# A change to a kernel

A Trainium2 kernel in raw Bass. Each change is traced through the code before it is run; then its result is given, and at the end why.

## The inputs

From the reference program:

~~~python
kernel_name = 'mk_seq_postln_d1_jaxref_r4_fd86f1'
_drawn_inputs = setup_inputs
def setup_inputs(seed: int=0):
    np.random.seed(seed)
    _w = jnp.asarray
    def _L0_attn_setup():
        import math
        import jax, jax.numpy as jnp
        import numpy as np
        N_HEADS = 16
        D_EMBED = 256
        key = jax.random.key(seed)
        ks = jax.random.split(key, 5)
        b, l, d = (2, 512, D_EMBED)
        return {'x': jax.random.normal(ks[0], (b, l, d), dtype=jnp.float32), 'w_in': jax.random.normal(ks[1], (3 * d, d), dtype=jnp.float32) * 0.02, 'b_in': jax.random.normal(ks[2], (3 * d,), dtype=jnp.float32) * 0.02, 'w_out': jax.random.normal(ks[3], (d, d), dtype=jnp.float32) * 0.02, 'b_out': jax.random.normal(ks[4], (d,), dtype=jnp.float32) * 0.02}
    _L0_attn_in = _L0_attn_setup()
    def _L0_ffn_setup():
        import jax, jax.numpy as jnp
        import numpy as np
        N_HEAD = 16
        N_ACTIVE = 4
        D_MODEL = 256
        D_ATTN = 64
        B = 4
        S = 512
        key = jax.random.key(seed)
        ks = jax.random.split(key, 6)
        sc = 1.0 / np.sqrt(D_MODEL).astype(np.float32)
        return {'x': jax.random.normal(ks[0], (B, S, D_MODEL), jnp.float32), 'Wq': jax.random.normal(ks[1], (D_MODEL, N_HEAD * D_ATTN), jnp.float32) * sc, 'bq': jnp.zeros((N_HEAD * D_ATTN,), jnp.float32), 'Wk': jax.random.normal(ks[2], (D_MODEL, N_HEAD * D_ATTN), jnp.float32) * sc, 'bk': jnp.zeros((N_HEAD * D_ATTN,), jnp.float32), 'Wv': jax.random.normal(ks[3], (D_MODEL, N_HEAD * D_ATTN), jnp.float32) * sc, 'bv': jnp.zeros((N_HEAD * D_ATTN,), jnp.float32), 'Wr': jax.random.normal(ks[4], (D_MODEL, N_HEAD), jnp.float32) * sc, 'br': jnp.zeros((N_HEAD,), jnp.float32), 'Wo': jax.random.normal(ks[5], (N_ACTIVE * D_ATTN, D_MODEL), jnp.float32) * (1.0 / np.sqrt(N_ACTIVE * D_ATTN).astype(np.float32)), 'bo': jnp.zeros((D_MODEL,), jnp.float32)}
    _L0_ffn_in = _L0_ffn_setup()
    _d = {'L0_attn_x': _L0_attn_in['x'], 'L0_attn_w_in': _L0_attn_in['w_in'], 'L0_attn_b_in': _L0_attn_in['b_in'], 'L0_attn_w_out': _L0_attn_in['w_out'], 'L0_attn_b_out': _L0_attn_in['b_out'], 'L0_ffn_Wq': _L0_ffn_in['Wq'], 'L0_ffn_bq': _L0_ffn_in['bq'], 'L0_ffn_Wk': _L0_ffn_in['Wk'], 'L0_ffn_bk': _L0_ffn_in['bk'], 'L0_ffn_Wv': _L0_ffn_in['Wv'], 'L0_ffn_bv': _L0_ffn_in['bv'], 'L0_ffn_Wr': _L0_ffn_in['Wr'], 'L0_ffn_br': _L0_ffn_in['br'], 'L0_ffn_Wo': _L0_ffn_in['Wo'], 'L0_ffn_bo': _L0_ffn_in['bo']}
    _x0 = _d['L0_attn_x']
    _d['L0_attn_x'] = jax.random.normal(jax.random.fold_in(jax.random.key(seed), 1), (4, 2048, 256), dtype=_x0.dtype)
    del _x0
    return _d
def setup_inputs(seed=0):
    import zlib
    import numpy as np
    out = dict(_drawn_inputs(seed))
    spreads = {'L0_ffn_bq': (0.0, 0.8),
     'L0_ffn_bk': (0.0, 0.8),
     'L0_ffn_bv': (0.0, 0.1),
     'L0_ffn_br': (0.0, 0.1),
     'L0_ffn_bo': (0.0, 0.1)}
    factors = {'L0_attn_b_in': 5.613}
    for name, (base, spread) in spreads.items():
        noise = np.random.default_rng([zlib.crc32(name.encode()), seed]).standard_normal(out[name].shape)
        drawn = base * np.exp(spread * noise) if base else spread * noise
        out[name] = jnp.asarray(drawn.astype(out[name].dtype))
    for name, factor in factors.items():
        out[name] = (out[name] * factor).astype(out[name].dtype)
    return out
~~~

## The kernel

This version passes the check below. Parts that the changes do not touch are left out, as marked.

~~~python
import concourse.bass as bass
from concourse import mybir
from contextlib import ExitStack
F32 = mybir.dt.float32
BF16 = mybir.dt.bfloat16
U32 = mybir.dt.uint32
I32 = mybir.dt.int32
ALU = mybir.AluOpType
ACT = mybir.ActivationFunctionType
AX = mybir.AxisListType
ds = bass.ds
P = 128
B, L, D = 4, 2048, 256
NT = L // P
KC = D // P
CH = 512
NCH = L // CH
TPC = CH // P
AH, AD = 16, D // 16
GH = P // AD
FH, FD = 4, 64
NR = 16
# ... lines 23 to 30 left out
A_SLOTS = 4
UNITS = 4
CREDIT = A_SLOTS
def schedule(mode):
# ... lines 35 to 39 left out
    if mode == "AF":
        for u in units:
            A = lambda *i: [("A", u, n) for n in i]
            proj = u % UNITS == 0
            F, T = [("F", u, 0), ("F", u, 1)], [("T", u, 0), ("T", u, 1)]
# ... lines 45 to 50 left out
    F = lambda u: [("F", u, 0), ("F", u, 1)] * (u < 2 * UNITS)
    T = lambda u: [("T", u, 0), ("T", u, 1)]
    P = lambda u, i: [("P", u, i)] * (u % UNITS == 0)
# ... lines 54 to 65 left out
def build(nc, x, w_in, b_in, w_out, b_out, wq, bq, wk, bk, wv, bv, wr, br, wo, bo, out):
    ctx = ExitStack()
    with ctx:
        sb = lambda name, shape, dt=F32: ctx.enter_context(nc.sbuf_tensor(name, shape, dt))
        sem = lambda name: ctx.enter_context(nc.semaphore(name))
        ctx.enter_context(nc.allow_non_contiguous_dma(reason="bias columns"))
        x1_dram = nc.dram_tensor("x1_rows", [NT, P, D], F32).ap()
        ident = sb("ident", [P, P])
        w_inT = sb("w_inT", [P, KC, 3 * D])
        w_outT = sb("w_outT", [P, KC, D])
        wo_sb = sb("wo_sb", [P, KC, D])
        wr_sb = sb("wr_sb", [P, KC, NR])
        b_in_rows = sb("b_in_rows", [P, 3 * D])
        b_out_rows = sb("b_out_rows", [P, D])
        bo_rows = sb("bo_rows", [P, D])
        br_row = sb("br_row", [1, NR])
        qk_bias = sb("qk_bias", [P, 4])
        wv_sel = sb("wv_sel", [P, KC, FH * FD])
        bv_sel = sb("bv_sel", [P, FH * FD])
        wqk_sel = sb("wqk_sel", [P, KC, 2, 2 * FD])
        bqk_sel = sb("bqk_sel", [P, 2])
# ... lines 87 to 94 stand in the diff
        shared = sb("shared", [P, 2 * L])
        probs = shared[:, 0:L]
        probsT = shared[:, L:2 * L].rearrange("p (f k) -> p f k", f=HALF)
        y = shared[:, :].rearrange("p (t d) -> p t d", t=NT)
        qk32 = shared[:, 0:L].rearrange("p (s n) -> p s n", s=4)
# ... lines 100 to 112 stand in the diff
        nmax = sb("nmax", [P, HALF, NT, AH])
        esum = sb("esum", [P, HALF, NT, AH])
        att = sb("att", [P, NT, AH])
# ... lines 116 to 118 left out
        mv = sb("mv", [P, NT, 2])
# ... lines 120 to 124 left out
        xsum = sb("xsum", [P, KC])
        route = sb("route", [1, 4 * NR])
        top_i = sb("top_i", [1, 8], U32)
        head_i = sb("head_i", [1, 8], I32)
        ps = ctx.enter_context(nc.psum_tensor("ps", [P, 8, CH], F32))
        O_BANK, FP_BANK = 6, 7
        bank = lambda n: ps[:, n, :]
        bank_rows = lambda n: ps[:, n, :].rearrange("p (t d) -> p t d", d=D)
        const_in = sem("const_in")
        const_made = sem("const_made")
# ... lines 135 to 140 stand in the diff
        q32_ready = sem("q32_ready")
        k32_ready = sem("k32_ready")
        q_split = sem("q_split")
        k_split = sem("k_split")
        stack_in = [sem("stack_in_even"), sem("stack_in_odd")]
        filled = sem("filled")
        min_ready = sem("min_ready")
        fmin_ready = sem("fmin_ready")
        tile_read = sem("tile_read")
        pv_done = sem("pv_done")
        o_rec = sem("o_rec")
        o_read = sem("o_read")
        comb = sem("comb")
        comb_e = sem("comb_e")
        v_ready = sem("v_ready")
        v_read = sem("v_read")
        o1_ready = sem("o1_ready")
        o1_tr = sem("o1_tr")
        o1T_ready = sem("o1T_ready")
        res_in = sem("res_in")
        res_ready = sem("res_ready")
        yp_ready = sem("yp_ready")
        y_ready = sem("y_ready")
# ... lines 164 to 166 left out
        n_ready = sem("n_ready")
        n_out = sem("n_out")
        x1_tr = sem("x1_tr")
        x1T_ready = sem("x1T_ready")
        rt = sem("rt")
        rt_mm = sem("rt_mm")
        rt_e = sem("rt_e")
        wv_in = sem("wv_in")
        fv_ready = sem("fv_ready")
        fv_read = sem("fv_read")
        fpw_in = sem("fpw_in")
# ... lines 178 to 184 stand in the diff
        LN_STEPS, BN_STEPS = 6, 3
        COMB_STEPS = 6
        ROUTE_STEPS = 11
        N_CONST = 8
        HEAD_DMAS = 12
        SEL_DMAS = 8
        PROJ = (FH + 1) * NCH
# ... lines 192 to 209 left out
        PA, PAF, PF = Phase("A"), Phase("AF"), Phase("F")
        def filled_before(b):
            return 0 if b is None else BODIES * (PA.tiles + PAF.tiles * b)
        def mins_before(b):
            return 0 if b is None else BODIES * (len(PA.mins) + len(PAF.mins) * b)
        def flat(ap):
            return ap.rearrange("p a n -> p (a n)")
# ... lines 217 to 224 left out
        def _(sp):
# ... lines 226 to 229 left out
            sp.dma_start(wr_sb[:, :, :], wr.rearrange("(c p) n -> p c n", p=P)).then_inc(const_in, 16)
            sp.dma_start(b_in_rows[:, :], b_in.partition_broadcast(P)).then_inc(const_in, 16)
            sp.dma_start(b_out_rows[:, :], b_out.partition_broadcast(P)).then_inc(const_in, 16)
            sp.dma_start(bo_rows[:, :], bo.partition_broadcast(P)).then_inc(const_in, 16)
# ... lines 234 to 245 stand in the diff
                    sp.wait_ge(k_split, (b + 1) * NCH * K_STEPS)
                    for r in range(GH):
                        sp.wait_ge(filled, before + (hh * (GH - 1) * tiles if r == 0 else (hh * GH + r - 1) * tiles))
                        for side, levels in ((0, Q_LEVEL), (1, K_LEVEL)):
                            for g, lv in enumerate(levels):
                                sp.dma_start(stack[g * AD:(g + 1) * AD, r % 2, side, :],
                                             flat(split[r * AD:(r + 1) * AD, side, ds(hh, 1), lv, :])
# ... lines 253 to 270 stand in the diff
                    sp.dma_start(wv_sel[:, :, ds(h * FD, FD)],
                                 wv[:, ds(i * FD, FD)].rearrange("(c p) n -> p c n", p=P)).then_inc(wv_in, 16)
                    sp.dma_start(bv_sel[:, ds(h * FD, FD)],
                                 bv[ds(i * FD, FD)].partition_broadcast(P)).then_inc(wv_in, 16)
                def load_head(hh):
                    done = (b * PROJ + hh * NCH) * 2
# ... lines 277 to 279 left out
                    for s, (w, bias) in enumerate(((wq, bq), (wk, bk))):
                        for twice in range(2):
                            sp.dma_start(wqk_sel[:, :, s, twice * FD:(twice + 1) * FD],
                                         w[:, ds(i * FD, FD)].rearrange("(c p) n -> p c n", p=P)).then_inc(fpw_in, 16)
                            sp.dma_start(bqk_sel[twice * FD:(twice + 1) * FD, s:s + 1],
                                         bias[ds(i * FD, FD)].rearrange("(p a) -> p a", a=1)).then_inc(fpw_in, 16)
                with sp.Fori(0, 1 if phase is PAF else FH + 1) as hh:
# ... lines 287 to 303 stand in the diff
        def _(pool):
            pool.memset(ident[:, :], 0.0).then_inc(const_made, 1)
            pool.memset(one[:, :], 1.0).then_inc(const_made, 1)
            pool.memset(vals[:, :, :, FD:FD + 1], 1.0).then_inc(const_made, 1)
# ... lines 308 to 336 stand in the diff
                        H = P // 2
                        low, high, every = (0, H), (H, P), (0, P)
                        q_to = lambda i, r: flat(fq[r[0]:r[1], ds(par, 1), i, ds(c * CH, CH)])
# ... lines 340 to 363 left out
                        pool.drain()
                        pool.tensor_copy(k_to(0, high), kr(high)).then_inc(fsp, 1)
                        pool.drain()
# ... lines 367 to 378 stand in the diff
        def _(pe):
            pe.wait_ge(const_made, 4)
            pe.wait_ge(const_in, 16 * N_CONST)
# ... lines 382 to 390 left out
            pe.wait_ge(wT_read, 1)
            for s in range(4):
                last = pe.matmul(ps[:, 6, s:s + 1], buf_c[0:1, s * P:(s + 1) * P], one[:, :],
# ... lines 394 to 433 stand in the diff
                start = filled_before(b) + CREDIT + it * phase.tiles
                if phase is not PF:
# ... lines 436 to 489 left out
            queries_keys(0, ())
            with pe.Fori(0, FH) as h:
# ... lines 492 to 520 stand in the diff
                    pe.wait_ge(k32_ready, (b + 2) * NCH * 2)
# ... lines 522 to 563 stand in the diff
                mins = mins_before(b) + it * len(phase.mins)
                for tile in phase.act:
                    kind, u, n = tile
                    par, jj = u // UNITS, u % UNITS
                    src = ring(phase.slot[tile])
                    if kind == "A":
                        act.wait_ge(min_ready, mins + phase.min_no[tile])
                        where = (slice(None), n % HALF, TPC * jj + n // HALF, ds(it * 2 + par, 1))
                        act.activation(src, src, ACT.Exp, bias=nmax[where], scale=-1.0,
                                       accum_out=esum[where]).then_inc(tile_read, 1)
                    elif kind == "F":
                        if n == 0:
                            act.wait_ge(min_ready, mins + phase.min_no["F", u, 1])
                        act.activation(probs[:, n * TILE:(n + 1) * TILE], src, ACT.Exp,
                                       bias=fnmax[:, :], scale=-1.0).then_inc(tile_read, 1)
# ... lines 579 to 586 left out
            def step(b, phase):
                act.wait_ge(comb, b * COMB_STEPS + 2)
                act.activation(stats32[:, 1:3, :], stats32[:, 1:3, :], ACT.Exp).then_inc(comb_e, 1)
# ... lines 590 to 625 stand in the diff
        def _(dve):
            v_b_in = b_in_rows[:, :].rearrange("p (h c i) -> p c h i", h=AH, c=3)
            dve.wait_ge(const_in, 16 * N_CONST)
# ... lines 629 to 644 left out
            def queries(b, free, used):
                with dve.Fori(0, NCH) as c:
                    k = b * NCH + c
                    level = lambda lv: split[:, 0, :, lv, ds(c * CH, CH)]
                    queries, rest = qk32[:, 0:2, :], rest32[:, 0:2, :]
                    for what, count in free:
                        dve.wait_ge(what, count)
                    dve.wait_ge(filled, used)
                    dve.wait_ge(qk_ready, k * 4 + 2)
                    dve.wait_ge(q_split, k * Q_STEPS)
                    for s in range(2):
                        last = dve.tensor_scalar(qk32[:, s, :], bank(2 + s), qk_bias[:, s:s + 1],
                                                 -float(AD) ** -0.5, ALU.add, ALU.mult)
                    last.then_inc(q32_ready, 1)
                    dve.wait_ge(q32_ready, k + 1)
                    dve.tensor_copy(level(0), queries).then_inc(q_split, 1)
                    dve.wait_ge(q_split, k * Q_STEPS + 1)
                    dve.tensor_tensor(rest, queries, level(0), ALU.subtract).then_inc(q_split, 1)
                    dve.wait_ge(q_split, k * Q_STEPS + 2)
                    dve.tensor_copy(level(1), rest).then_inc(q_split, 1)
                    dve.wait_ge(q_split, k * Q_STEPS + 3)
                    dve.tensor_tensor(level(2), rest, level(1), ALU.subtract).then_inc(q_split, 1)
# ... lines 667 to 707 left out
            def step(b, phase):
                n = NT * AH
                lows = nmax[:, :, :, :].rearrange("p f t a -> p f (t a)")
# ... lines 711 to 717 stand in the diff
                                  ALU.subtract).then_inc(comb, 1)
                dve.wait_ge(comb_e, b + 1)
                dve.tensor_tensor(stats32[:, 1:3, :], stats32[:, 1:3, :], sums, ALU.mult).then_inc(comb, 1)
# ... lines 721 to 723 left out
                dve.reciprocal(stats32[:, 4, :], stats32[:, 3, :]).then_inc(comb, 1)
                dve.wait_ge(comb, base + 5)
# ... lines 726 to 737 stand in the diff
                        last = dve.bn_stats(st[:, t, :], flat(y[:, ds(c * TPC + t, 1), :]))
                    last.then_inc(bn_ready, 1)
                    dve.drain()
                    for t in range(TPC):
                        last = dve.bn_aggr(mv_chunk[:, t, :], st[:, t, :])
                    last.then_inc(bn_ready, 1)
                    dve.wait_ge(bn_ready, k * BN_STEPS + 2)
                    dve.tensor_copy(mv[:, ds(c * TPC, TPC), :], mv_chunk[:, :, :]).then_inc(bn_ready, 1)
                    dve.wait_ge(bn_ready, k * BN_STEPS + 3)
                def norm_factors(n):
# ... lines 748 to 755 left out
                    dve.wait_ge(ln, base + 4)
                    dve.tensor_scalar(newt[:, :], newt[:, :], -0.5, 1.5, ALU.mult, ALU.add).then_inc(ln, 1)
# ... lines 758 to 790 stand in the diff
                                                      route[:, 49:50], route[:, 50:51], route[:, 52:60])
# ... lines 792 to 798 stand in the diff
                dve.wait_ge(rt_e, b + 1)
                dve.reciprocal(rec, total).then_inc(rt, 1)
                dve.wait_ge(rt, base + 4)
# ... lines 802 to 810 left out
                dve.tensor_scalar(order[:, 0:FH], order[:, 0:FH], -1.0, None, ALU.mult).then_inc(rt, 1)
                dve.drain()
                dve.max(back, order).then_inc(rt, 1)
# ... lines 814 to 820 stand in the diff
                        dve.wait_ge(wv_in, (b + 1) * 2 * FH * 16)
                        dve.wait_ge(fv_ready, b * NCH + c + 1)
                        for t in range(TPC):
                            last = dve.tensor_tensor(
                                vals[:, ds(c * TPC + t, 1), :, 0:FD].rearrange("p a h n -> p (a h) n"),
                                ps[:, 2 + 2 * half + t // 2, (t % 2) * D:(t % 2 + 1) * D].rearrange("p (h n) -> p h n", h=FH),
# ... lines 827 to 835 stand in the diff
                    k_to = lambda i: fk[:, 0, i, ds(c * CH, CH)]
# ... lines 837 to 857 left out
                    dve.tensor_copy(k_to(0)[H:P], fmid[H:P, :]).then_inc(fsp, 1)
                    dve.drain()
# ... lines 860 to 871 stand in the diff
                                         ("Wq", "bq", "Wk", "bk", "Wv", "bv", "Wr", "br", "Wo", "bo")]
# ... lines 873 to 883 left out
    out = nc.dram_tensor("out_rows", (B, L, D), _mybir.dt.float32, kind="ExternalOutput").ap()
# ... lines 885 to 887 left out
~~~

## The check

Each version is built for the chip and then run in the instruction-level simulator with its race detector on. The run must end, and the outputs must be finite and agree with the reference within bounds. A version can fail by a data race, a semaphore race, a deadlock, NaN or inf, wrong values, a read of memory that it has not written, or a refusal by the build. The simulator fills memory that was never written with NaN and refuses most reads of bytes that still belong to an earlier tile. The race detector takes semaphore waits and drains, with what follows from them, as order. Queue order serves between TensorE's matmuls and transposes, except in the row-tile case below; on another engine it does not order a compute instruction's write after an earlier compute instruction's read, whatever the distance. It also counts as data races, when nothing orders them, two engines on one PSUM bank and 32-partition quadrant, reads included; two matmuls from different row tiles of one tiling mode into one bank and quadrant; and two Pool instructions in which different Q7 cores both read or both write the same 16 partitions, the cores being counted from each operand's start partition. A wait on an engine's compute instruction covers its earlier compute instructions. Most reads of SBUF or PSUM bytes last written under another tensor's name are refused, padding included.

## Change 1, to the kernel above

~~~diff
--- before.py
+++ after.py
@@ -87,8 +87,13 @@
         one = sb("one", [1, 1])
         split = sb("split", [P, 2, 2, LV, L], BF16)
         stack = sb("stack", [P, 2, 2, L], BF16)
-        fq = sb("fq", [P, 2, 3, L], BF16)
-        fk = sb("fk", [P, 2, 2, L], BF16)
+        fq_mem = sb("fq_mem", [P, 3 * L])
+        fq = fq_mem[:, :].bitcast(BF16).rearrange("p (a s l) -> p a s l", a=2, s=3)
+        fk_mem = sb("fk_mem", [P, 2 * L])
+        fk = fk_mem[:, :].bitcast(BF16).rearrange("p (a s l) -> p a s l", a=2, s=2)
+        rows_q = fq_mem[:, 0:NT * D].rearrange("p (t d) -> p t d", t=NT)
+        rows_k = fk_mem[:, :].rearrange("p (t d) -> p t d", t=NT)
+        stats32 = fq_mem[:, NT * D:NT * D + 6 * NT * AH].rearrange("p (s n) -> p s n", s=6)
         vals = sb("vals", [P, NT, FH, FD + 1])
         x1T = sb("x1T", [P, KC, L])
         fo = sb("fo", [P, NT, FH * FD])
@@ -100,13 +105,11 @@
         rest32 = shared[:, L:2 * L].rearrange("p (s n) -> p s n", s=4)
         w_rows = shared[:, 0:6 * D].rearrange("p (t d) -> p t d", t=6)
         w_out_rows = shared[:, 6 * D:8 * D].rearrange("p (t d) -> p t d", t=KC)
-        stats32 = shared[:, 0:6 * NT * AH].rearrange("p (s n) -> p s n", s=6)
         buf_a = sb("buf_a", [P, TPC * D])
         buf_b = sb("buf_b", [P, TPC * D])
         buf_c = sb("buf_c", [P, TPC * D])
-        rows_in = buf_a[:, :].rearrange("p (t d) -> p t d", t=TPC)
-        chunkT = buf_b[:, :].rearrange("p (c n) -> p c n", c=KC)
-        rows_mid = buf_c[:, :].rearrange("p (t d) -> p t d", t=TPC)
+        xT = [b[:, :].rearrange("p (c n) -> p c n", c=KC) for b in (buf_a, buf_b)]
+        oT = buf_c[:, :].rearrange("p (c n) -> p c n", c=KC)
         f32s = buf_a[:, :].rearrange("p (s n) -> p s n", s=2)
         frest = buf_b[:, :].rearrange("p (s n) -> p s n", s=2)
         fmid = buf_c[:, 0:CH // 2].bitcast(BF16)
@@ -135,6 +138,7 @@
         wT_ready = sem("wT_ready")
         wT_read = sem("wT_read")
         x_in = sem("x_in")
+        mid_in = sem("mid_in")
         x_tr = sem("x_tr")
         xT_ready = sem("xT_ready")
         qk_ready = sem("qk_ready")
@@ -178,7 +182,6 @@
         fp_ready = sem("fp_ready")
         fp_read = sem("fp_read")
         fsp = sem("fsp")
-        fo_stage = sem("fo_stage")
         N_BODY = 2 * UNITS
         BODIES = FH * 2
         Q_STEPS = K_STEPS = 4
@@ -234,12 +237,12 @@
             sp.dma_start(br_row[:, :], row(br)).then_inc(const_in, 16)
             x_rows = x.rearrange("b (t p) d -> (b t) p d", p=P)
             out_tiles = out.rearrange("b (t p) d -> (b t) p d", p=P)
-            def load_x(b, phase, after=True):
+            def load_rows(dst, src, done, free):
                 with sp.Fori(0, NCH) as c:
-                    sp.wait_ge(y_ready, b * 2 * NCH + c if phase else (b * 2 - 1) * NCH if after else 0)
-                    sp.wait_ge(x_tr, (b * 2 * NCH + phase * NCH + c) * TPC)
-                    sp.dma_start(rows_in, x_rows[ds((b * NCH + c) * TPC, TPC), :, :].rearrange("t p d -> p t d")
-                                 ).then_inc(x_in, 16)
+                    for what, count in free:
+                        sp.wait_ge(what, count)
+                    sp.dma_start(dst[:, ds(c * TPC, TPC), :], src(c).rearrange("t p d -> p t d")).then_inc(done, 16)
+            x_chunk = lambda b: lambda c: x_rows[ds((b * NCH + c) * TPC, TPC), :, :]
             def stack_heads(b, before, tiles, load_head=None):
                 with sp.Fori(0, 2) as hh:
                     sp.wait_ge(q_split, (b + 1) * NCH * Q_STEPS)
@@ -253,18 +256,17 @@
                                              ).then_inc(stack_in[r % 2], 16)
                         if load_head and r % UNITS == 0:
                             load_head(hh * 2 + r // UNITS + 1)
-            load_x(0, 0, False)
+            load_rows(rows_k, x_chunk(0), x_in, ())
+            load_rows(rows_q, x_chunk(0), mid_in, ())
             stack_heads(0, 0, PA.tiles // 2)
             def step(b, phase):
-                load_x(b, 1)
+                if phase is PAF:
+                    load_rows(rows_k, x_chunk(b + 1), x_in,
+                              ((y_ready, b * 2 * NCH), (x_tr, (b * 2 + 1) * NCH)))
                 with sp.Fori(0, NCH) as c:
-                    k = b * 2 * NCH + c
-                    sp.wait_ge(n_out, k * 16)
-                    sp.wait_ge(n_ready, (k + 1) * TPC)
-                    sp.dma_start(x1_dram[ds((c + 1) * TPC - TPC, TPC), :, :].rearrange("t p d -> p t d"),
-                                 rows_mid).then_inc(n_out, 16)
-                if phase is PAF:
-                    load_x(b + 1, 0)
+                    sp.wait_ge(n_ready, (b * 2 * NCH + c + 1) * TPC)
+                    sp.dma_start(x1_dram[ds(c * TPC, TPC), :, :].rearrange("t p d -> p t d"),
+                                 y[:, ds(c * TPC, TPC), :]).then_inc(n_out, 16)
                 with sp.Fori(0, FH) as h:
                     sp.wait_ge(rt, (b + 1) * ROUTE_STEPS)
                     i = sp.value_load(head_i[0:1, ds(h % FH, 1)], min_val=0, max_val=NR - 1)
@@ -287,17 +289,15 @@
                     load_head(hh)
                 if phase is PAF:
                     stack_heads(b + 1, filled_before(b), PAF.tiles // 2, load_head)
+                scored = filled_before(b) + BODIES * phase.tiles
+                load_rows(rows_k, lambda c: x1_dram[ds(c * TPC, TPC), :, :], res_in,
+                          ((filled, scored), (n_out, (b * 2 + 1) * NCH * 16)))
+                if phase is PAF:
+                    load_rows(rows_q, x_chunk(b + 1), mid_in, ((filled, scored),))
                 with sp.Fori(0, NCH) as c:
-                    sp.wait_ge(fsp, (b + 1) * PROJ)
-                    sp.wait_ge(y_ready, (b * 2 + 1) * NCH + c)
-                    sp.dma_start(rows_in, x1_dram[ds(c * TPC, TPC), :, :].rearrange("t p d -> p t d")
-                                 ).then_inc(res_in, 16)
-                with sp.Fori(0, NCH) as c:
-                    k = (b * 2 + 1) * NCH + c
-                    sp.wait_ge(n_out, k * 16)
-                    sp.wait_ge(n_ready, (k + 1) * TPC)
+                    sp.wait_ge(n_ready, ((b * 2 + 1) * NCH + c + 1) * TPC)
                     sp.dma_start(out_tiles[ds((b * NCH + c) * TPC, TPC), :, :].rearrange("t p d -> p t d"),
-                                 rows_mid).then_inc(n_out, 16)
+                                 y[:, ds(c * TPC, TPC), :]).then_inc(n_out, 16)
             next_batches(sp, step)
             sp.wait_ge(n_out, B * 2 * NCH * 16)
         @block.gpsimd
@@ -308,29 +308,24 @@
             pool.wait_ge(const_made, 3)
             pool.affine_select(out=ident[:, :], in_=ident[:, :], compare_op=ALU.not_equal, fill=1.0, base=0,
                                pattern=[[-1, P]], channel_multiplier=1).then_inc(const_made, 1)
-            def split_keys(b, used):
+            def split_keys(b):
                 with pool.Fori(0, NCH) as c:
-                    pool.wait_ge(const_in, 16 * N_CONST)
-                    pool.wait_ge(filled, used)
                     k = b * NCH + c
                     level = lambda lv: split[:, 1, :, lv, ds(c * CH, CH)]
                     keys, rest = qk32[:, 2:4, :], rest32[:, 2:4, :]
-                    pool.wait_ge(k32_ready, k * 2 + 2)
-                    pool.tensor_copy(level(0), keys).then_inc(k_split, 1)
-                    pool.drain()
+                    pool.wait_ge(k_split, k * K_STEPS + 1)
                     pool.tensor_tensor(rest, keys, level(0), ALU.subtract).then_inc(k_split, 1)
-                    pool.drain()
-                    pool.tensor_copy(level(1), rest).then_inc(k_split, 1)
-                    pool.drain()
+                    pool.wait_ge(k_split, k * K_STEPS + 3)
                     pool.tensor_tensor(level(2), rest, level(1), ALU.subtract).then_inc(k_split, 1)
-            split_keys(0, 0)
+            split_keys(0)
             def step(b, phase):
                 with pool.Fori(0, NCH) as c:
-                    pool.wait_ge(x_tr, (b * 2 * NCH + NCH + c + 1) * TPC)
-                    pool.tensor_tensor(rows_in, rows_in, b_out_rows[:, :].unsqueeze(1).to_broadcast([P, TPC, D]),
+                    pool.wait_ge(x_tr, (b * 2 + 1) * NCH + c + 1)
+                    rows = rows_q[:, ds(c * TPC, TPC), :]
+                    pool.tensor_tensor(rows, rows, b_out_rows[:, :].unsqueeze(1).to_broadcast([P, TPC, D]),
                                        ALU.add).then_inc(res_ready, 1)
                 if phase is PAF:
-                    split_keys(b + 1, filled_before(b))
+                    split_keys(b + 1)
                 def split_head(hh, par):
                     with pool.Fori(0, NCH) as c:
                         k = b * PROJ + hh * NCH + c
@@ -367,12 +362,9 @@
                 with pool.Fori(0, FH) as h:
                     split_head(h + 1, (h + 1) % 2)
                 with pool.Fori(0, NCH) as c:
-                    pool.wait_ge(o_read, (b + 1) * FH * NT)
-                    k = (b * 2 + 1) * NCH + c
-                    pool.wait_ge(o1_tr, k)
-                    pool.tensor_copy(rows_mid, fo[:, ds(c * TPC, TPC), :]).then_inc(fo_stage, 1)
-                    pool.wait_ge(res_in, (b * NCH + c + 1) * 16)
-                    pool.tensor_tensor(rows_in, rows_in, bo_rows[:, :].unsqueeze(1).to_broadcast([P, TPC, D]),
+                    pool.wait_ge(res_in, (b + 1) * NCH * 16)
+                    rows = rows_k[:, ds(c * TPC, TPC), :]
+                    pool.tensor_tensor(rows, rows, bo_rows[:, :].unsqueeze(1).to_broadcast([P, TPC, D]),
                                        ALU.add).then_inc(res_ready, 1)
             next_batches(pool, step)
         @block.tensor
@@ -394,40 +386,42 @@
                                  start=True, stop=True)
             last.then_inc(wT_ready, 1)
             pe.wait_ge(wT_read, 2)
-            def transpose_x(k):
-                pe.wait_ge(x_in, (k + 1) * 16)
-                for cc in range(KC):
-                    for t in range(TPC):
-                        last = pe.transpose(ps[:, cc, t * P:(t + 1) * P],
-                                            rows_in[:, t, cc * P:(cc + 1) * P], ident[:, :])
-                last.then_inc(x_tr, TPC)
-                pe.wait_ge(xT_ready, k + 1)
-            def project_rows(done, w, bank0, rowsT=chunkT):
+            def project_rows(done, rowsT, w, bank0):
                 for t in range(TPC):
                     for cc in range(KC):
                         last = pe.matmul(ps[:, bank0 + t // 2, (t % 2) * D:(t % 2 + 1) * D],
                                          rowsT[:, cc, t * P:(t + 1) * P], w[:, cc, :],
                                          start=(cc == 0), stop=(cc == KC - 1))
                 last.then_inc(done, 1)
-            def transpose_rows(done, bank0):
+            def transpose_chunk(done, rows, c, bank0):
                 for cc in range(KC):
                     for t in range(TPC):
                         last = pe.transpose(ps[:, bank0 + cc, t * P:(t + 1) * P],
-                                            rows_mid[:, t, cc * P:(cc + 1) * P], ident[:, :])
+                                            rows[:, c * TPC + t, cc * P:(cc + 1) * P], ident[:, :])
                 last.then_inc(done, 1)
-            def queries_keys(b, free):
-                with pe.Fori(0, NCH) as c:
+            def queries_keys(b, free, router=None):
+                def transpose_x(c):
+                    pe.wait_ge(xT_ready, b * 2 * NCH + c)
+                    transpose_chunk(x_tr, rows_k, c, 0)
+                pe.wait_ge(x_in, (b + 1) * NCH * 16)
+                for what, count in free:
+                    pe.wait_ge(what, count)
+                transpose_x(0)
+                transpose_x(1)
+                if router:
+                    router()
+                for c in range(NCH):
                     k = b * NCH + c
-                    for what, count in free:
-                        pe.wait_ge(what, count)
-                    transpose_x(b * 2 * NCH + c)
+                    pe.wait_ge(xT_ready, b * 2 * NCH + c + 1)
                     pe.wait_ge(q32_ready, k)
                     pe.wait_ge(k32_ready, k * 2)
                     for s in range(4):
                         for cc in range(KC):
-                            last = pe.matmul(bank(2 + s), w_inT[:, cc, s * P:(s + 1) * P], chunkT[:, cc, :],
+                            last = pe.matmul(bank(2 + s), w_inT[:, cc, s * P:(s + 1) * P], xT[c % 2][:, cc, :],
                                              start=(cc == 0), stop=(cc == KC - 1))
                         last.then_inc(qk_ready, 1)
+                    if c + 2 < NCH:
+                        transpose_x(c + 2)
             def scores(phase, b, h, qp):
                 it = h * 2 + qp
                 ab = 0 if b is None else b + 1
@@ -492,29 +486,44 @@
                 with pe.Fori(0, 2) as qp:
                     scores(PA, None, h, qp)
             def step(b, phase):
-                with pe.Fori(0, NCH) as c:
-                    pe.wait_ge(tile_read, filled_before(b) + CREDIT)
-                    pe.wait_ge(n_ready, b * 2 * NCH * TPC)
-                    k = b * 2 * NCH + c
-                    transpose_x(k + NCH)
+                def transpose_x(c):
+                    pe.wait_ge(xT_ready, (b * 2 + 1) * NCH + c)
+                    transpose_chunk(x_tr, rows_q, c, 0)
+                def output(c):
+                    pe.wait_ge(o1T_ready, b * 2 * NCH + c + 1)
+                    pe.wait_ge(y_ready, b * 2 * NCH + c)
+                    project_rows(yp_ready, oT, w_outT, 6)
+                pe.wait_ge(mid_in, (b + 1) * NCH * 16)
+                pe.wait_ge(tile_read, filled_before(b) + CREDIT)
+                transpose_x(0)
+                transpose_x(1)
+                for c in range(NCH):
+                    pe.wait_ge(xT_ready, (b * 2 + 1) * NCH + c + 1)
                     pe.wait_ge(v_read, b * NCH + c)
-                    project_rows(v_ready, w_inT[:, :, 2 * D:3 * D], 2)
+                    project_rows(v_ready, xT[c % 2], w_inT[:, :, 2 * D:3 * D], 2)
+                    if c + 2 < NCH:
+                        transpose_x(c + 2)
+                    if c:
+                        output(c - 1)
                     pe.wait_ge(o1_ready, b * NCH + c + 1)
-                    transpose_rows(o1_tr, 4)
-                    pe.wait_ge(o1T_ready, k + 1)
-                    pe.wait_ge(y_ready, k)
-                    project_rows(yp_ready, w_outT, 6)
-                with pe.Fori(0, NCH) as c:
+                    pe.wait_ge(o1T_ready, b * 2 * NCH + c)
+                    transpose_chunk(o1_tr, fo, c, 4)
+                output(NCH - 1)
+                for c in range(NCH):
                     pe.wait_ge(n_ready, (b * 2 * NCH + c + 1) * TPC)
-                    pe.wait_ge(x1T_ready, b * NCH + c)
-                    transpose_rows(x1_tr, 0)
-                pe.wait_ge(rt, b * ROUTE_STEPS + 1)
-                for cc in range(KC):
-                    last = pe.matmul(ps[0:1, 2, 0:NR], xsum[:, cc:cc + 1], wr_sb[:, cc, :],
-                                     start=(cc == 0), stop=(cc == KC - 1))
-                last.then_inc(rt_mm, 1)
+                    if c >= 2:
+                        pe.wait_ge(x1T_ready, b * NCH + c - 1)
+                    transpose_chunk(x1_tr, y, c, 2 * (c % 2))
+                def router():
+                    pe.wait_ge(rt, b * ROUTE_STEPS + 1)
+                    for cc in range(KC):
+                        last = pe.matmul(ps[0:1, 6, 0:NR], xsum[:, cc:cc + 1], wr_sb[:, cc, :],
+                                         start=(cc == 0), stop=(cc == KC - 1))
+                    last.then_inc(rt_mm, 1)
                 if phase is PAF:
-                    queries_keys(b + 1, ((x1T_ready, (b + 1) * NCH), (rt, b * ROUTE_STEPS + 2)))
+                    queries_keys(b + 1, ((x1T_ready, (b + 1) * NCH),), router)
+                else:
+                    router()
                 pe.wait_ge(wv_in, (b + 1) * 2 * FH * 16)
                 if phase is PAF:
                     pe.wait_ge(q32_ready, (b + 2) * NCH)
@@ -522,42 +531,62 @@
                 for c in range(NCH):
                     if c >= 2:
                         pe.wait_ge(fv_read, b * NCH + c - 1)
-                    project_rows(fv_ready, wv_sel, 2 + 2 * (c % 2), x1T[:, :, c * CH:(c + 1) * CH])
+                    project_rows(fv_ready, x1T[:, :, c * CH:(c + 1) * CH], wv_sel, 2 + 2 * (c % 2))
                 with pe.Fori(0, NCH) as c:
                     for s in range(2):
                         project_chunk(b, 0, c, s)
                 with pe.Fori(0, FH) as h:
                     with pe.Fori(0, 2) as qp:
                         scores(phase, b, h, qp)
-                with pe.Fori(0, NCH) as c:
-                    pe.wait_ge(tile_read, filled_before(b) + CREDIT + BODIES * phase.tiles)
-                    k = (b * 2 + 1) * NCH + c
-                    pe.wait_ge(fo_stage, b * NCH + c + 1)
-                    transpose_rows(o1_tr, 4)
-                    pe.wait_ge(o1T_ready, k + 1)
-                    pe.wait_ge(y_ready, k)
-                    project_rows(yp_ready, wo_sb, 6)
+                k = (b * 2 + 1) * NCH
+                def transpose_fo(c):
+                    if c >= 2:
+                        pe.wait_ge(o1T_ready, k + c - 1)
+                    transpose_chunk(o1_tr, fo, c, 2 * (c % 2))
+                pe.wait_ge(tile_read, filled_before(b) + CREDIT + BODIES * phase.tiles)
+                pe.wait_ge(o_read, (b + 1) * FH * NT)
+                transpose_fo(0)
+                transpose_fo(1)
+                for c in range(NCH):
+                    pe.wait_ge(o1T_ready, k + c + 1)
+                    pe.wait_ge(fp_read, (b + 1) * PROJ * 2)
+                    if c >= 2:
+                        pe.wait_ge(y_ready, k + c - 1)
+                    project_rows(yp_ready, xT[c % 2], wo_sb, 4 + 2 * (c % 2))
+                    if c + 2 < NCH:
+                        transpose_fo(c + 2)
             next_batches(pe, step)
         @block.scalar
         def _(act):
             act.wait_ge(const_made, 4)
             act.activation(frec[0:1, :], one[:, :], ACT.Copy).then_inc(tile_read, CREDIT)
-            def chunk_copy(done, src_bank):
-                act.activation(chunkT, ps[:, src_bank:src_bank + 2, :], ACT.Copy).then_inc(done, 1)
+            def chunk_copy(done, dst, src_bank):
+                act.activation(dst, ps[:, src_bank:src_bank + 2, :], ACT.Copy).then_inc(done, 1)
             def keys(b, free):
-                with act.Fori(0, NCH) as c:
+                def copy_x(c):
+                    act.wait_ge(x_tr, b * 2 * NCH + c + 1)
+                    if c >= 2:
+                        act.wait_ge(qk_ready, (b * NCH + c - 1) * 4)
+                    chunk_copy(xT_ready, xT[c % 2], 0)
+                act.wait_ge(wT_read, 3)
+                for what, count in free:
+                    act.wait_ge(what, count)
+                copy_x(0)
+                copy_x(1)
+                for c in range(NCH):
                     k = b * NCH + c
-                    act.wait_ge(wT_read, 3)
-                    for what, count in free:
-                        act.wait_ge(what, count)
-                    act.wait_ge(x_tr, (b * 2 * NCH + c + 1) * TPC)
-                    act.wait_ge(qk_ready, k * 4)
-                    chunk_copy(xT_ready, 0)
+                    level = lambda lv: split[:, 1, :, lv, c * CH:(c + 1) * CH]
                     act.wait_ge(k_split, k * K_STEPS)
                     for s in (2, 3):
                         act.wait_ge(qk_ready, k * 4 + s + 1)
                         act.activation(qk32[:, s, :], bank(2 + s), ACT.Identity,
                                        bias=qk_bias[:, s:s + 1]).then_inc(k32_ready, 1)
+                    act.wait_ge(k32_ready, k * 2 + 2)
+                    act.activation(level(0), qk32[:, 2:4, :], ACT.Copy).then_inc(k_split, 1)
+                    if c + 2 < NCH:
+                        copy_x(c + 2)
+                    act.wait_ge(k_split, k * K_STEPS + 2)
+                    act.activation(level(1), rest32[:, 2:4, :], ACT.Copy).then_inc(k_split, 1)
             def exps(phase, b, h, qp):
                 it = h * 2 + qp
                 start = filled_before(b) + it * phase.tiles
@@ -590,36 +619,44 @@
                 def roots(n):
                     act.wait_ge(ln, n * LN_STEPS + 1)
                     act.activation(rstd[:, :], var[:, :], ACT.Sqrt).then_inc(ln_sq, 1)
-                with act.Fori(0, NCH) as c:
-                    k = b * 2 * NCH + c
-                    act.wait_ge(x_tr, (k + NCH + 1) * TPC)
-                    act.wait_ge(yp_ready, k)
-                    chunk_copy(xT_ready, 0)
-                    act.wait_ge(o1_tr, k + 1)
-                    act.wait_ge(v_ready, b * NCH + c + 1)
-                    chunk_copy(o1T_ready, 4)
+                def copy_x(c):
+                    act.wait_ge(x_tr, (b * 2 + 1) * NCH + c + 1)
+                    if c < 2:
+                        act.wait_ge(yp_ready, b * 2 * NCH)
+                    else:
+                        act.wait_ge(v_ready, b * NCH + c - 1)
+                    chunk_copy(xT_ready, xT[c % 2], 0)
+                copy_x(0)
+                copy_x(1)
+                for c in range(NCH):
+                    if c + 2 < NCH:
+                        copy_x(c + 2)
+                    act.wait_ge(o1_tr, b * 2 * NCH + c + 1)
+                    act.wait_ge(yp_ready, b * 2 * NCH + c)
+                    chunk_copy(o1T_ready, oT, 4)
                 roots(b * 2)
-                with act.Fori(0, NCH) as c:
+                for c in range(NCH):
                     act.wait_ge(x1_tr, b * NCH + c + 1)
-                    act.activation(x1T[:, :, ds(c * CH, CH)], ps[:, 0:2, :], ACT.Copy).then_inc(x1T_ready, 1)
+                    chunk_copy(x1T_ready, x1T[:, :, c * CH:(c + 1) * CH], 2 * (c % 2))
                 act.wait_ge(rt, b * ROUTE_STEPS + 3)
                 act.activation(route[:, NR:2 * NR], route[:, 0:NR], ACT.Exp, bias=route[:, 48:49],
                                accum_out=route[:, 49:50]).then_inc(rt_e, 1)
                 if phase is PAF:
-                    keys(b + 1, ((yp_ready, (b * 2 + 1) * NCH), (n_ready, (b * 2 + 1) * NCH * TPC)))
+                    keys(b + 1, ((n_out, (b * 2 + 1) * NCH * 16), (filled, filled_before(b))))
                 with act.Fori(0, FH) as h:
-                    act.wait_ge(n_ready, (b * 2 + 1) * NCH * TPC)
+                    act.wait_ge(n_out, (b * 2 + 1) * NCH * 16)
                     if phase is PAF:
                         act.wait_ge(q_split, (b + 2) * NCH * Q_STEPS)
                         act.wait_ge(k_split, (b + 2) * NCH * K_STEPS)
                     with act.Fori(0, 2) as qp:
                         exps(phase, b, h, qp)
-                with act.Fori(0, NCH) as c:
-                    act.wait_ge(fsp, (b + 1) * PROJ)
+                act.wait_ge(fsp, (b + 1) * PROJ)
+                for c in range(NCH):
                     k = (b * 2 + 1) * NCH + c
                     act.wait_ge(o1_tr, k + 1)
-                    act.wait_ge(yp_ready, k)
-                    chunk_copy(o1T_ready, 4)
+                    if c >= 2:
+                        act.wait_ge(yp_ready, k - 1)
+                    chunk_copy(o1T_ready, xT[c % 2], 2 * (c % 2))
                 roots(b * 2 + 1)
             next_batches(act, step)
         @block.vector
@@ -711,7 +748,6 @@
                 sums = esum[:, :, :, :].rearrange("p f t a -> p f (t a)")
                 base = b * COMB_STEPS
                 dve.wait_ge(tile_read, filled_before(b) + CREDIT)
-                dve.wait_ge(k_split, (b + 1) * NCH * K_STEPS)
                 dve.tensor_tensor(stats32[:, 0, :], lows[:, 0, :], lows[:, 1, :], ALU.min).then_inc(comb, 1)
                 dve.wait_ge(comb, base + 1)
                 dve.tensor_tensor(stats32[:, 1:3, :], stats32[:, 0:1, :].to_broadcast([P, HALF, n]), lows,
@@ -726,12 +762,12 @@
                 dve.tensor_tensor(att[:, :, :].rearrange("p t a -> p (t a)"), stats32[:, 3, :], stats32[:, 4, :],
                                   ALU.mult).then_inc(comb, 1)
                 dve.drain()
-                def add_rows(k, c):
+                def add_rows(k, c, rows, bank0):
                     dve.wait_ge(yp_ready, k + 1)
                     dve.wait_ge(res_ready, k + 1)
                     for j in range(2):
-                        last = dve.tensor_tensor(y[:, ds(c * TPC + 2 * j, 2), :], bank_rows(6 + j),
-                                                 rows_in[:, 2 * j:2 * j + 2, :], ALU.add)
+                        last = dve.tensor_tensor(y[:, ds(c * TPC + 2 * j, 2), :], bank_rows(bank0 + j),
+                                                 rows[:, ds(c * TPC + 2 * j, 2), :], ALU.add)
                     last.then_inc(y_ready, 1)
                     dve.drain()
                     for t in range(TPC):
@@ -758,33 +794,36 @@
                     dve.wait_ge(ln, base + 5)
                     dve.tensor_tensor(rstd[:, :], rstd[:, :], newt[:, :], ALU.mult).then_inc(ln, 1)
                     dve.drain()
-                def norm_chunk(k, c):
-                    dve.wait_ge(n_out, k * 16)
+                def norm_chunk(c):
                     for t in range(TPC):
                         at = c * TPC + t
-                        last = dve.tensor_scalar(rows_mid[:, t, :], flat(y[:, ds(at, 1), :]), mv[:, ds(at, 1), 0],
+                        rows = flat(y[:, ds(at, 1), :])
+                        last = dve.tensor_scalar(rows, rows, mv[:, ds(at, 1), 0],
                                                  rstd[:, ds(at, 1)], ALU.subtract, ALU.mult)
                     last.then_inc(n_ready, TPC)
-                with dve.Fori(0, NCH) as c:
-                    k = b * 2 * NCH + c
+                def attend(c):
+                    heads = lambda ap: ap.rearrange("p t (h i) -> p t h i", h=AH)
+                    out_rows = heads(fo[:, ds(c * TPC, TPC), :])
                     dve.wait_ge(v_ready, b * NCH + c + 1)
-                    dve.wait_ge(o1_tr, k)
-                    dve.wait_ge(n_out, b * 2 * NCH * 16)
-                    heads = lambda ap: ap.rearrange("p t (h i) -> p t h i", h=AH)
+                    dve.wait_ge(o1_tr, b * 2 * NCH)
                     for j in range(2):
-                        last = dve.tensor_tensor(heads(rows_mid[:, 2 * j:2 * j + 2, :]), heads(bank_rows(2 + j)),
+                        last = dve.tensor_tensor(out_rows[:, 2 * j:2 * j + 2], heads(bank_rows(2 + j)),
                                                  v_b_in[:, 2:3, :, :].to_broadcast([P, 2, AH, AD]), ALU.add)
                     last.then_inc(v_read, 1)
                     dve.wait_ge(v_read, b * NCH + c + 1)
-                    dve.tensor_tensor(heads(rows_mid), heads(rows_mid),
+                    dve.tensor_tensor(out_rows, out_rows,
                                       att[:, ds(c * TPC, TPC), :].unsqueeze(3).to_broadcast([P, TPC, AH, AD]),
                                       ALU.mult).then_inc(o1_ready, 1)
-                    add_rows(k, c)
+                attend(0)
+                with dve.Fori(0, NCH - 1) as c:
+                    attend(c + 1)
+                    dve.wait_ge(n_out, b * 2 * NCH * 16)
+                    dve.wait_ge(k_split, (b + 1) * NCH * K_STEPS)
+                    add_rows(b * 2 * NCH + c, c, rows_q, 6)
+                add_rows(b * 2 * NCH + NCH - 1, NCH - 1, rows_q, 6)
                 norm_factors(b * 2)
                 with dve.Fori(0, NCH) as c:
-                    dve.wait_ge(o1_tr, b * 2 * NCH + NCH)
-                    dve.wait_ge(x1_tr, b * NCH + c)
-                    norm_chunk(b * 2 * NCH + c, c)
+                    norm_chunk(c)
                 base = b * ROUTE_STEPS
                 logits, probs_r = route[:, 0:NR], route[:, NR:2 * NR]
                 best, order, low, total, rec, back = (route[:, 32:40], route[:, 40:48], route[:, 48:49],
@@ -792,7 +831,7 @@
                 dve.wait_ge(x1T_ready, (b + 1) * NCH)
                 dve.tensor_reduce(xsum[:, :], x1T[:, :, :], AX.X, ALU.add).then_inc(rt, 1)
                 dve.wait_ge(rt_mm, b + 1)
-                dve.scalar_tensor_tensor(logits, ps[0:1, 2, 0:NR], 1.0 / L, br_row[:, :],
+                dve.scalar_tensor_tensor(logits, ps[0:1, 6, 0:NR], 1.0 / L, br_row[:, :],
                                          ALU.mult, ALU.add).then_inc(rt, 1)
                 dve.wait_ge(rt, base + 2)
                 dve.tensor_reduce(low, logits, AX.X, ALU.max, negate=True).then_inc(rt, 1)
@@ -814,7 +853,7 @@
                 dve.wait_ge(rt, base + 10)
                 dve.tensor_scalar(head_i[:, :], back, -1.0, None, ALU.mult).then_inc(rt, 1)
                 if phase is PAF:
-                    queries(b + 1, (), filled_before(b))
+                    queries(b + 1, ((n_out, (b * 2 + 1) * NCH * 16),), filled_before(b))
                 with dve.Fori(0, NCH // 2) as pair:
                     for half in range(2):
                         c = pair * 2 + half
@@ -827,9 +866,8 @@
                                 bv_sel[:, :].rearrange("p (h n) -> p h n", h=FH), ALU.add)
                         last.then_inc(fv_read, 1)
                 with dve.Fori(0, NCH) as c:
-                    dve.wait_ge(n_out, (b * 2 + 1) * NCH * 16)
                     if phase is PAF:
-                        dve.wait_ge(x_tr, (b * 2 + 3) * NCH * TPC)
+                        dve.wait_ge(x_tr, (b * 2 + 3) * NCH)
                         dve.wait_ge(qk_ready, (b + 2) * NCH * 4)
                     H = P // 2
                     q_to = lambda i: fq[:, 0, i, ds(c * CH, CH)]
@@ -860,12 +898,13 @@
                 with dve.Fori(0, FH) as h:
                     with dve.Fori(0, 2) as qp:
                         minima(phase, b, h, qp)
-                with dve.Fori(0, NCH) as c:
-                    add_rows((b * 2 + 1) * NCH + c, c)
+                with dve.Fori(0, NCH // 2) as pair:
+                    for half in range(2):
+                        c = pair * 2 + half
+                        add_rows((b * 2 + 1) * NCH + c, c, rows_k, 4 + 2 * half)
                 norm_factors(b * 2 + 1)
                 with dve.Fori(0, NCH) as c:
-                    dve.wait_ge(o1_tr, (b + 1) * 2 * NCH)
-                    norm_chunk((b * 2 + 1) * NCH + c, c)
+                    norm_chunk(c)
             next_batches(dve, step)
 _INS = ["x", "w_in", "b_in", "w_out", "b_out"]
 _ALL = ["L0_attn_" + n for n in _INS] + ["L0_ffn_" + n for n in
~~~

### Trace

1. Hunks in diff order.
- Buffers: `fq_mem` (6144 floats) and `fk_mem` (4096) carry `fq`, `fk`, `rows_q`, `rows_k` and `stats32`. `stats32` leaves `shared`. `buf_a` and `buf_b` become the pair `xT`, and `buf_c` becomes `oT`.
- Semaphores: `mid_in` is added, `fo_stage` is removed, and `x_tr` now counts 1 per chunk.
- SP: `load_rows` replaces `load_x`. x1 and the output are stored from `y`, and the `fsp` wait before the residual load is gone.
- Pool: it keeps only the two subtractions of the key split. Residual adds go in place in `rows_q` and `rows_k`.
- PE: transposes run ahead by two chunks, and the router matmul moves to bank 6, inside `queries_keys(b + 1)`. The FFN output alternates banks 4/5 and 6/7.
- ACT: `copy_x` runs ahead, and ACT makes key levels 0 and 1.
- DVE: `attend` runs one chunk ahead through `fo`, `norm_chunk` works in place in `y`, and the router result is read from bank 6.

2. Do the views fit and stay disjoint? `NT * D` = 4096. `stats32` takes 6·256 = 1536 floats, 4096 to 5632 of 6144. `rows_k` fills the 4096 exactly. In bf16, 2·3·2048 elements are 6144 floats. `rows_q` and `stats32` do not overlap, and the views share their tensor's name. This closes.

3. Is the four-step key split ordered across ACT and Pool? For k = 0: ACT waits `k32_ready` 2 and makes level 0 (`k_split` 1). Pool waits 1 and writes `rest` (2). ACT waits 2 and makes level 1 (3). Pool waits 3 and writes level 2 (4). ACT rewrites the keys of chunk 1 after `act.wait_ge(k_split, k * K_STEPS)`, which is 4. Every increment waits for the previous one, so each value has one meaning. Clean.

4. Does the initial `queries_keys(0, ())` run? There is no router here. PE transposes chunk 0 with `xT_ready` ≥ 0, and ACT's `copy_x(0)` raises it to 1. PE's `transpose_x(1)` needs 1, and `copy_x(1)` gives 2. Chunk c = 0 needs 1 and multiplies from `xT[0]`. `transpose_x(2)` needs 2. ACT's `copy_x(2)` needs `qk_ready` ≥ (0+2−1)·4 = 4, which chunk 0's matmuls give. At the last trip, `transpose_x(3)` needs 3 and chunk 3 needs 4. No cycle arises with the first-batch call.

5. The attention half of step b = 0. `x_tr` and `xT_ready` stand at 4.
- PE's `transpose_x(0)` needs `xT_ready` 4, and `transpose_x(1)` needs 5, from ACT's `copy_x(0)`. ACT's `copy_x(0)` waits `x_tr` 5 and `yp_ready` 0.
- PE's c = 0: `v_ready`, then `transpose_x(2)` needing 6, then `o1_ready` 1 from `attend(0)`, then the transpose of `fo` into banks 4 and 5.
- ACT's c = 0: `copy_x(2)` needs `v_ready` 1, then the copy into `oT`.
- PE's c = 1 issues `output(0)`, needing `o1T_ready` 1. ACT's next write of `oT` waits `yp_ready` 1.
- DVE's loop runs `attend(c + 1)` before `add_rows(c)`, matching PE, which issues v of chunk c+1 before `output(c)`.
- At c = 3 the final `output(3)` needs `o1T_ready` 4 and `y_ready` 3.
This half progresses. `xT_ready` ends at 8.

6. Is `y` over `shared` safe? It covers the key and remainder bytes of the split. `add_rows` follows `dve.wait_ge(k_split, (b + 1) * NCH * K_STEPS)`, so ACT's and Pool's uses are finished, and the query split is DVE's own, with the `dve.drain()` printed ahead of `add_rows` in between. The residual add on Pool waits for the chunk's `x_tr`, and DVE waits `res_ready`. Ordered.

7. The x1 transposes, b = 0. PE alternates banks 0/1 and 2/3, and c = 2 waits `x1T_ready` 1. ACT copies the four chunks and `x1T_ready` reaches 4. DVE then makes `xsum`, so `rt` = 1. PE enters `queries_keys(1, ..., router)`.

8. Can the moved router wait on itself? PE's order is now
`transpose_x(0)`
`transpose_x(1)`
`if router: router()`.
With b' = 1, `transpose_x(c)` waits `xT_ready` ≥ 1·2·4 + c. For c = 0 that is 8, already met. For c = 1 it is 9, which requires ACT's `copy_x(0)` inside `keys(1, ...)`.

On ACT, `keys(b + 1, ...)` stands after
`act.wait_ge(rt, b * ROUTE_STEPS + 3)`
and the route exponential. With b = 0 it needs `rt` ≥ 3.

On DVE, `rt` 1 is the `xsum` reduce. Then `dve.wait_ge(rt_mm, b + 1)` stands before the logits (`rt` 2), and the maximum (`rt` 3) follows `dve.wait_ge(rt, base + 2)`. So `rt` 3 needs `rt_mm` ≥ 1.

The printed increment of `rt_mm` is `last.then_inc(rt_mm, 1)` inside `router()`, which PE reaches only after `transpose_x(1)`.

The cycle is: PE's `transpose_x(1)` waits for `xT_ready` 9; ACT would give it, but is held at `rt` 3; DVE is held at `rt_mm` 1; PE's router sits behind its own wait.

9. Can anything break the cycle? Each engine has its own instruction stream, and a wait in it holds what follows; the Trainium skill describes the ACT and DVE queues as strict FIFO. PE's reorder only pulls weight loads ahead and keeps matmuls in program order. `xT_ready` is raised by ACT's `keys` and `step` copies: 4 + 4 by this point, so 8 and not 9. No extra increment is printed. The previous version had the router matmul before `queries_keys`, where its only wait was `rt` ≥ 1. The cycle therefore closes on every schedule, in the first PAF step.

10. Remaining places, briefly. In the FFN tail, SP loads `rows_k` and `rows_q` after `(filled, scored)` without the former wait on `fsp`. Pool's `split_head(h + 1, (h + 1) % 2)` at h = 3 writes head 4's pieces into parity 0 of `fq` and `fk`, under those rows. The printed waits do not order its last chunk before the DMA; the score lines that could are left out. This is a likely data race, but it lies after the point where PE stops.

11. ACT's wait on `n_out` 4·16 before `keys` needs SP's x1 stores. SP issues those after loading `rows_k` for the next batch, which waits `x_tr` ≥ 4 and `y_ready` ≥ 0, both met. SP adds no second cycle.

12. Weighing: the router cycle is certain and is met at b = 0 between the attention and FFN halves. The traced accesses before it are ordered. The missing `fsp` order is only probable and comes later. The forecast is a hang: PE at `xT_ready` 9, ACT at `rt` 3, DVE at `rt_mm` 1.

Verdict before the run: it deadlocks (chance of passing: 2 in 100).

### Result

The version deadlocked.

~~~text
DeadlockException: Deadlock detected!
simulate(): machine quiescent with 24 timeline(s) still parked — deadlock:
  core 0 I-11256: parked on SemWait { wait: SyncWait { sync_type: semaphore, id: 140, ant_name: Some("rt"), wait_mode: sem_ge_reg, wait_value: None, wait_reg: Some("SP_tmp_614") }, receive_overhead_ns: 0 }
  core 0 I-11355: parked on SemWait { wait: SyncWait { sync_type: semaphore, id: 112, ant_name: Some("k_split"), wait_mode: sem_ge_reg, wait_value: None, wait_reg: Some("Pool_tmp_1576") }, receive_overhead_ns: 8 }
  core 0 I-2649: parked on SemWait { wait: SyncWait { sync_type: semaphore, id: 107, ant_name: Some("xT_ready"), wait_mode: sem_ge_reg, wait_value: None, wait_reg: Some("PE_tmp_2646") }, receive_overhead_ns: 29 }
[cut]
~~~

## Trying a fix

Step 8 found this fault: the message shows PE parked on `xT_ready` and SP on `rt`; values are in registers, and the ACT and DVE entries are cut. The fix puts the router ahead of `transpose_x(1)`. Step 10's likely race gets its `fsp` wait back.

~~~diff
--- before.py
+++ after.py
@@ -292,5 +292,5 @@
                 scored = filled_before(b) + BODIES * phase.tiles
                 load_rows(rows_k, lambda c: x1_dram[ds(c * TPC, TPC), :, :], res_in,
-                          ((filled, scored), (n_out, (b * 2 + 1) * NCH * 16)))
+                          ((filled, scored), (fsp, (b + 1) * PROJ), (n_out, (b * 2 + 1) * NCH * 16)))
                 if phase is PAF:
                     load_rows(rows_q, x_chunk(b + 1), mid_in, ((filled, scored),))
@@ -408,7 +408,7 @@
                     pe.wait_ge(what, count)
                 transpose_x(0)
-                transpose_x(1)
                 if router:
                     router()
+                transpose_x(1)
                 for c in range(NCH):
                     k = b * NCH + c
~~~

`transpose_x(0)` needs only `xT_ready` 8, already met; the router then raises `rt_mm`, DVE reaches `rt` 3, and ACT's `keys` gives `xT_ready` 9. `PROJ` counts all five head splits, none of which needs the later residual load, so the restored `fsp` wait adds no likely cycle; SP's queue order lets it hold the `rows_q` load too. The main risk is a race later in the rewritten schedule, or one involving left-out lines, that the deadlock hid. Chance of passing: 77 in 100.

The patched version passed the check.

The run confirms that the router ahead of `transpose_x(1)` ends the deadlock; the patched version was not run on a chip. It cures the cycle and keeps `transpose_x(0)` ahead of the router; `transpose_x(1)` now follows the router but still runs ahead of chunk 0's matmuls. Calling `router()` before `queries_keys` would serve too. The `fsp` wait gives up the reload's overlap with the last split; no run tested it alone, and its need rests partly on left-out lines.

## Why change 1 failed

A wait holds every later instruction of its engine's stream, as the code's streams show, so a producer must not stand behind a wait that its own result has to release. Before the change the router matmul was issued ahead of `queries_keys`, which protected these lines. A chip would hang too: the Trainium skill's page on debugging hangs names unsatisfiable semaphore waits as a cause.

The trace in hindsight. Step 8 decided it, with step 9 ruling out another source of the missing increment. Step 4 places `transpose_x(3)` at the last trip; the code issues it in the trip c = 1, which does not change that step's conclusion.

Step 10's likely second fault, the missing `fsp` order before the reload of `rows_k` and `rows_q`, was not shown by a run: the deadlock comes first, and the patched version has the order back. There `(fsp, (b + 1) * PROJ)` precedes the `rows_k` load, and the `rows_q` load follows on the same SP stream.

To carry over. When a producer such as the router matmul is moved behind a wait, follow that wait to the engine that meets it and check that this engine is not itself waiting, earlier in its stream, for the moved producer's result, directly or through another engine, as ACT here waits through DVE.
